# A change to a kernel

A Trainium2 kernel in raw Bass. Each change is traced through the code before it is run; then its result is given, and at the end why.

## The inputs

From the reference program:

~~~python
kernel_name = 'mk_macaron_d1_jaxref_r8_d07b52'
~~~

The reference program's inputs, by name, type and shape:

~~~text
L0_attn_x: float32 [4, 1024, 128]
L0_attn_w_qkv: float32 [128, 384]
L0_attn_w_proj: float32 [128, 128]
L0_ffn_router_w: float32 [128, 14]
L0_ffn_rms_w: float32 [14, 128]
L0_ffn_w1: float32 [14, 128, 256]
L0_ffn_w2: float32 [14, 256, 128]
L0_ffn_rms_w_s: float32 [2, 128]
L0_ffn_w1_s: float32 [2, 128, 256]
L0_ffn_w2_s: float32 [2, 256, 128]
~~~

## The kernel

This version passes the check below. Parts that the changes do not touch are left out, as marked.

~~~python
import math
from contextlib import ExitStack
import concourse.bass as bass
import numpy as np
from concourse import mybir
from concourse.alu_op_type import AluOpType as ALU
F32 = mybir.dt.float32
BF16 = mybir.dt.bfloat16
U32 = mybir.dt.uint32
I32 = mybir.dt.int32
ACT = mybir.ActivationFunctionType
AXX = mybir.AxisListType.X
P = 128
BATCH, SEQ, D = 4, 1024, 128
HEADS, DH = 16, 8
HID = 256
E_ROUTED, E_SHARED = 14, 2
EXPERTS = E_ROUTED + E_SHARED
LN_EPS, RMS_EPS, GATE_EPS = 1e-5, 1.1920929e-07, 1e-9
TILES = BATCH * SEQ // P
BT = SEQ // P
CT = 4
CHUNK = CT * P
# ... lines 24 to 30 stand in the diff
GC = CHUNKS // GROUPS
TOP_K = 2
RTILES = (TOP_K * GT * P + E_ROUTED * (P - 1)) // P
PAIRS = (RTILES + 1) // 2
RTILES = 2 * PAIRS
RS = 16
UNROLL = 4
LOOPS = (5, 2)
ROUTED = GROUPS * PAIRS
BLOCK = 4
BLOCKS = GT // BLOCK
MOVES = TOP_K * GT
MOVE_SEMS = 2
SCATTERS, GATHERS = (0, 1, 4, 5), (2, 3, 6, 7)
GH = 4
UNITS = HEADS // GH
PARTS = 3
TERMS = PARTS * PARTS * DH
PASS1_ROWS = TERMS + PARTS
PASS2_ROWS = PASS1_ROWS + PARTS
HALF = 512
VW = DH + 1
# ... lines 53 to 57 left out
def first_pass_banks():
    banks = []
    for it in range(BT):
        if it >= 4:
            banks += [([(h, it, 0, HALF)], 0) for h in range(GH)]
        width = P * (it % 4 + 1)
        each = {1: 4, 2: 2, 3: 1, 4: 1}[it % 4 + 1]
        for h0 in range(0, GH, each):
# ... lines 66 to 72 left out
assert sum(BANKS_IN) == NB
# ... lines 74 to 81 left out
BODY_STEPS = ([(0, 0, s) for s in range(TURN, NS)] + [(0, g, s) for g in range(1, UNITS) for s in range(NS)]
# ... lines 83 to 99 left out
NEXT_BATCHS = ("xn0", "xn1", "q0", "q1", "k0", "k1", "v0", "v1")
START = [(0, 0, 0, n) for n in (*NEXT_BATCHS, "max")]
USES = [(db, g, s, n) for db, g, s in BODY_STEPS for n in uses_at(g, s)]
USES_LAST = [(db, g, s, n) for db, g, s in LAST_STEPS for n in uses_at(g, s)
             if n not in NEXT_BATCHS and (g, s, n) != (UNITS - 1, 8, "max")]
END = [(1, 0, 1, "o1"), (1, 0, 2, "att0"), (1, 0, 3, "att1"), (1, 0, 4, "proj0"), (1, 0, 5, "proj1")]
def numbered(uses, g, s, db=0):
    return [(i, n) for i, (d, ug, us, n) in enumerate(uses) if (d, ug, us) == (db, g, s)]
SHARED_FIRST = NH
# ... lines 109 to 125 stand in the diff
STATS_AT = [7, 8, 9, 10]
NORM_TILES = BT // len(STATS_AT)
NORMED_IN = [3, 3, 2]
def build(nc, x, x_rows, w_qkv, w_proj, router_w, rms_w, w1, w2, rms_w_s, w1_s, w2_s, alibi, out):
    ctx = ExitStack()
    with ctx:
        def sb(name, shape, dt=F32):
            return ctx.enter_context(nc.sbuf_tensor(name, shape, dt))
        def sem(name):
            return ctx.enter_context(nc.semaphore(name))
        xs = sb("xs", [P, TILES, D])
        w12 = sb("w12", [P, EXPERTS, 2 * HID])
        w1s = w12[:, :, 0:HID]
        w2s = w12[:, :, HID:2 * HID].rearrange("p e (c d) -> p e c d", d=D)
        wr = sb("wr", [P, E_ROUTED])
        rms_rows = sb("rms_rows", [EXPERTS, D])
        rms_cols = sb("rms_cols", [P, EXPERTS])
        wqkv = sb("wqkv", [P, 3 * D])
        wproj = sb("wproj", [P, D])
# ... lines 145 to 158 left out
        xT2 = [sb(f"xT{i}", [P, CHUNK]) for i in range(2)]
        work = sb("work", [P, 2 * RING, CHUNK])
        th = [work[:, i, :] for i in range(RING)]
        uu = [work[:, RING + i, :] for i in range(RING)]
        mx8 = sb("mx8", [P, GT, 8])
        ix8 = sb("ix8", [P, GT, 8], U32)
        ixf = sb("ixf", [P, GT, TOP_K])
        chosen = sb("chosen", [P, E_ROUTED, GT], BF16)
        posf = sb("posf", [P, TOP_K, GT])
        pos = [sb(f"pos{i}", [P, TOP_K, GT], U32) for i in range(GROUPS)]
# ... lines 169 to 174 left out
        gates = [sb(f"gates{i}", [P, TOP_K, GT]) for i in range(GROUPS)]
        xld = [sb(f"xld{i}", [P, 2, D]) for i in range(2)]
        xTp = [sb(f"xTp{i}", [P, 2 * P]) for i in range(2)]
        ysb = [sb(f"ysb{i}", [P, 2, D]) for i in range(2)]
# ... lines 179 to 188 left out
        def table(*dims, rows=P):
            at = taken[0]
            taken[0] += int(np.prod(dims))
            assert taken[0] <= 4 * SEQ
            flat = region_a[0:rows, :, :].rearrange("p a n -> p (a n)")[:, at:taken[0]]
# ... lines 194 to 199 left out
        hot = table(TOP_K, GT, E_ROUTED)
        seen = table(E_ROUTED, GT)
        rank = table(E_ROUTED, GT)
        picked = table(TOP_K, GT, E_ROUTED)
        more_than = table(E_ROUTED, GT)
        ended = table(RTILES, E_ROUTED, rows=1)
        xn = region_a[:, 0, :].rearrange("p (t d) -> p t d", d=D)
# ... lines 207 to 209 left out
        att = region_b[:, 0, :].rearrange("p (t d) -> p t d", d=D)
        attT = region_b[:, 1, :]
        rest = region_b[:, 2, :]
        vst = region_b[:, 3, :].rearrange("p (t d) -> p t d", d=D)
        xh = region_b.rearrange("p a (t d) -> p (a t) d", d=D)
        def xh_tile(t):
            return xh[:, (t + GT) % TILES, :]
        got = [region.rearrange("p a (k t d) -> p (a k t) d", d=D, k=2).rearrange(
            "p (k t) d -> p k t d", k=TOP_K) for region in (region_a, region_c)]
        def got_rows(f, r, k, t):
            if f == 0 and r == 0:
                return xh[:, GT * (1 - t // BT) + BT * k + t % BT, :]
            return got[r][:, k, t, :]
        more_xT = region_a.rearrange("p a n -> p (a n)")[:, taken[0]:taken[0] + 2 * CHUNK]
        assert taken[0] + 2 * CHUNK <= 4 * SEQ
        w12c = [region_c[:, i, :].rearrange("p (a f) -> p a f", a=2) for i in range(UNROLL)]
        qp = sb("qp", [P, PARTS, SEQ], BF16)
        kp_f = sb("kp", [P, PARTS * SEQ // 2])
        kp = kp_f[:, :].bitcast(BF16).rearrange("p (c n) -> p c n", n=SEQ)
        vaug = sb("vaug", [P, BT, HEADS, VW])
        oT = [sb(f"oT{i}", [P, HALF]) for i in range(2)]
        xT = [xT2[0][:, :], xT2[1][:, :], more_xT[:, 0:CHUNK], more_xT[:, CHUNK:2 * CHUNK],
              kp_f[:, 0:CHUNK], kp_f[:, CHUNK:2 * CHUNK], oT[0][:, :], oT[1][:, :]]
        late_rows = region_c[:, :, :].rearrange("p a n -> p (a n)").bitcast(BF16).rearrange(
            "p (a h n) -> p a h n", a=2, h=GH)[0:PASS2_ROWS]
        qs = [sb(f"qs{g}", [PASS2_ROWS, GH, SEQ], BF16) for g in range(UNITS - 1)] + [late_rows[:, 0]]
        ks = [sb(f"ks{g}", [PASS2_ROWS, GH, SEQ], BF16) for g in range(UNITS - 1)] + [late_rows[:, 1]]
        ONES_ROWS = 16 * 2 * (UNITS - 1)
        pT = [[work[:, 4 * i + 2 * j:4 * i + 2 * j + 2, :] for j in range(2)] for i in range(2)]
        nmax = [sb(f"nmax{i}", [P, GH, BT]) for i in range(2)]
        nmax1 = sb("nmax_late_keys", [P, GH, 4])
        mrest = sb("mrest", [GH * BT, P])
        mp = sb("mp", [GH * BT, PARTS, P], BF16)
        rden = sb("rden", [P, 4, GH])
        al = kp_f[:, 0:SEQ]
        al_rest = vaug[:, :, :, :].rearrange("p t h c -> p (t h c)")[:, 0:SEQ]
        ap = qp
        sorted_x = [nc.dram_tensor(f"sorted_x{i}", [RTILES * P, D], F32, kind="Internal").ap()
                    for i in range(GROUPS)]
        sorted_y = [nc.dram_tensor(f"sorted_y{i}", [RTILES * P, D], F32, kind="Internal").ap()
                    for i in range(GROUPS)]
        q_scr = nc.dram_tensor("q_scr", [5, DH, HEADS, SEQ], BF16, kind="Internal").ap()
        k_scr = nc.dram_tensor("k_scr", [PARTS, DH, HEADS, SEQ], BF16, kind="Internal").ap()
        a_scr = nc.dram_tensor("a_scr", [PARTS, HEADS, SEQ], BF16, kind="Internal").ap()
        m_scr = nc.dram_tensor("m_scr", [2, PARTS, GH, BT, P], BF16, kind="Internal").ap()
        banks = ctx.enter_context(nc.psum_tensor("banks", [P, 8, 512], F32))
        ps_h = [banks[:, i, :] for i in range(RING)]
        ps_y = [banks[:, 4 + i, :] for i in range(2)]
# ... lines 258 to 263 left out
        ps_o = banks[:, 6, :]
# ... lines 265 to 277 left out
        ffn = []
        for f in range(2):
# ... lines 280 to 293 left out
            o.acc = sem(f"f{f}_shared_added")
# ... lines 295 to 304 left out
            ffn.append(o)
# ... lines 306 to 319 left out
        s_pw = sem("a_parts_written")
        s_rows = [sem(f"a_rows_loaded{g}") for g in range(UNITS)]
# ... lines 322 to 332 left out
        s_oz = sem("a_output_bank_zeroed")
# ... lines 334 to 336 left out
        def _(sp):
            def load_batch(b):
                sp.dma_start(xs[:, b * BT:(b + 1) * BT, :], x[:, b * BT:(b + 1) * BT, :]).then_inc(s_x[b], 16)
            sp.dma_start(al[0:HEADS, :], alibi).then_inc(s_al, 16)
            for b in range(GT // BT):
                load_batch(b)
            for dst, src in ((wr[:, :], router_w),
# ... lines 344 to 347 left out
                sp.dma_start(dst, src).then_inc(s_wsh, 16)
            for b in range(GT // BT, BATCH):
                load_batch(b)
            def fill(i):
                for at in range(0, RTILES, TILES):
                    n = min(TILES, RTILES - at)
                    sp.dma_start(sorted_x[i][at * P:(at + n) * P, :], x_rows[0:n * P, :]).then_inc(s_fill[i], 16)
            fill(0)
            for dst, src in ((w1s[:, 0:E_ROUTED, :], w1.rearrange("e d f -> d e f")),
                             *[(w2s[:, 0:E_ROUTED, c, :], w2[:, c * P:(c + 1) * P, :].rearrange(
                                 "e p d -> p e d")) for c in range(2)]):
                sp.dma_start(dst, src).then_inc(s_wrt, 16)
            fill(1)
            for dst, src in ((wqkv[:, :], w_qkv), (wproj[:, :], w_proj)):
                sp.dma_start(dst, src).then_inc(s_wat, 16)
            def constant_rows():
                sp.wait_ge(s_c, 1)
                for g in range(UNITS - 1):
                    for rows in (qs[g][TERMS:PASS1_ROWS], ks[g][PASS1_ROWS:PASS2_ROWS]):
                        sp.dma_start(rows.rearrange("p h (c n) -> p (h c) n", n=P),
                                     onesb[0:PARTS, :].unsqueeze(1).to_broadcast([PARTS, GH * BT, P])
                                     ).then_inc(s_ones, 16)
            def write_bias():
                sp.wait_ge(s_alp, 1)
                sp.dma_start(a_scr.rearrange("c h n -> h c n"), ap[0:HEADS, :, :]).then_inc(s_alw, 16)
                sp.wait_ge(s_alw, 16)
                for g in range(UNITS - 1):
                    bias_rows(g)
# ... lines 376 to 395 stand in the diff
                sp.dma_start(m_scr[g % 2].rearrange("c h t p -> (h t) c p"), mp[:, :, :]).then_inc(s_mw, 16)
                sp.wait_ge(s_mw, 16 * u + 16)
                sp.dma_start(qs[g][PASS1_ROWS:PASS2_ROWS, :, :],
                             m_scr[g % 2].rearrange("c h t p -> c h (t p)")).then_inc(s_mrow, 16)
            def rows_of(b, g, before):
                sp.wait_ge(s_pv, 2 + (before * UNITS + g + 1) * NS)
                load_rows(g)
            def pairs(f):
                o = ffn[f]
                def load(r, i, k):
                    q0 = r * PAIRS + k
                    if k >= 2 or r:
                        sp.wait_ge(o.pt, UNROLL * i + q0 - 1)
                    rows = sorted_x[r].rearrange("(j t p) d -> j p t d", p=P, t=2)
                    sp.dma_start(xld[q0 % 2][:, :, :], rows[bass.ds(UNROLL * i + k, 1)].rearrange(
                        "j p t d -> (j p) t d")).then_inc(o.xl[q0 % 2], 16)
                for r in range(GROUPS):
                    for s, count in moved(MOVES * SCATTERS[GROUPS * f + r], MOVES):
                        sp.wait_ge(s, count)
                    load(r, 0, 0)
                    load(r, 0, 1)
                    with sp.Fori(0, LOOPS[r]) as i:
                        for k in range(UNROLL):
                            load(r, i, k + 2)
                    for k in range(UNROLL * LOOPS[r] + 2, PAIRS):
                        load(r, 0, k)
# ... lines 422 to 429 stand in the diff
            sp.wait_ge(s_ones, ONES_ROWS)
            for rows in (qs[UNITS - 1][TERMS:PASS1_ROWS], ks[UNITS - 1][PASS1_ROWS:PASS2_ROWS]):
                sp.dma_start(rows, ks[0][PASS1_ROWS:PASS2_ROWS, :, :]).then_inc(s_alr, 16)
            bias_rows(UNITS - 1)
            load_rows(UNITS - 1)
            with sp.Fori(0, BATCH - 1) as b:
                max_rows(b, 1)
                max_rows(b, 2)
                write_parts(b + 1)
# ... lines 439 to 444 left out
            for g in range(1, UNITS):
                max_rows(BATCH - 1, g)
            pairs(1)
            for t in range(0, TILES, BLOCK):
                sp.wait_ge(ffn[1].add, t // BLOCK + 1)
                sp.dma_start(out[:, t:t + BLOCK, :], xs[:, t:t + BLOCK, :]).then_inc(s_out, 16)
            sp.wait_ge(s_out, 16 * (TILES // BLOCK))
        @block.gpsimd
        def _(pool):
# ... lines 454 to 482 left out
            def powers(t0, n, rms):
                v = slice(t0, t0 + n)
                w = slice(0, n)
# ... lines 486 to 503 left out
            def ffn_norms(f):
                o = ffn[f]
                for b in range(BATCH):
# ... lines 507 to 513 left out
                    for c in range(b * BT // CT, (b + 1) * BT // CT):
                        for t in range(c * CT, (c + 1) * CT):
# ... lines 516 to 518 left out
            def scatter(f, r):
                o = ffn[f]
                pool.wait_ge(o.pos, r + 1)
                pool.wait_ge(s_fill[r], 16 * -(-RTILES // TILES))
                for t in range(GT):
                    for k in range(TOP_K):
                        n = MOVES * SCATTERS[GROUPS * f + r] + TOP_K * t + k
# ... lines 526 to 530 left out
            def gather(f, r, first=0, end=MOVES):
                o = ffn[f]
# ... lines 533 to 535 left out
                for t in range(GT):
                    for k in range(TOP_K):
                        if not first <= TOP_K * t + k < end:
                            continue
                        n = MOVES * GATHERS[GROUPS * f + r] + TOP_K * t + k
# ... lines 541 to 545 left out
            def split(src, parts, tmp, n):
                nc.gpsimd.tensor_tensor(parts[:n, 0, :], src[:n, :], one[:n, :].to_broadcast([n, SEQ]), ALU.mult)
                pool.drain()
                nc.gpsimd.tensor_tensor(tmp[:n, :], src[:n, :], parts[:n, 0, :], ALU.subtract)
# ... lines 550 to 553 left out
            def values(b):
                v = vst[:, :, :].rearrange("p t (h d) -> p t h d", d=DH)
                for jt in range(BT):
                    if not isinstance(b, int):
                        pool.wait_ge(s_pv, 2 + b * UNITS * NS - (BT - 1 - jt))
                    nc.gpsimd.tensor_tensor(vaug[:, jt, :, 0:DH], v[:, jt, :, :],
                                            one[:, :].unsqueeze(2).to_broadcast([P, HEADS, DH]),
# ... lines 561 to 565 left out
            def make_parts(b, base, names):
                at = {n: i for i, (_, _, _, n) in enumerate(names)}
                pool.wait_ge(s_free, base + at["q1"] + 2)
                pool.wait_ge(s_pw, 128 * b)
# ... lines 570 to 578 left out
            nc.gpsimd.memset(vaug[:, :, :, DH:VW], 1.0)
# ... lines 580 to 586 left out
            with pool.Fori(0, BATCH - 1) as b:
                norm(b + 1)
                make_parts(b + 1, len(START) + b * len(USES), USES)
                pool.wait_ge(s_free, 2 + len(START) + b * len(USES) + [u[3] for u in USES].index("v1"))
# ... lines 591 to 597 left out
        def _(act):
            def transposed(f, i):
                o = ffn[f]
                act.wait_ge(o.xt, i + 1)
                nc.scalar.activation(xT[i], ps_t[i % 2], ACT.Copy).then_inc(o.xts, 1)
            def exps(f, r):
                act.wait_ge(ffn[f].lgs, r + 1)
                nc.scalar.activation(ex[:, :, :], below[:, :, :], ACT.Exp).then_inc(ffn[f].ex, 1)
            def run_ffn(f, prologue=False):
                o = ffn[f]
                shared = SHARED_OF[f]
                late, late_units = shared + ROUTED, NH * CHUNKS - shared
                def tanh(n):
                    act.wait_ge(o.h, n + 1)
                    nc.scalar.activation(th[n % RING], ps_h[n % RING], ACT.Tanh, scale=0.5).then_inc(o.t, 1)
# ... lines 613 to 615 left out
                for c in range(GC, CHUNKS):
                    transposed(f, c)
                for n in range(SHARED_FIRST, shared):
# ... lines 619 to 621 left out
                def bring(r, i, k):
                    q0 = r * PAIRS + k
                    act.wait_ge(o.pt, UNROLL * i + q0 + 1)
                    act.wait_ge(o.h, shared + UNROLL * i + q0 - 1)
                    nc.scalar.activation(xTp[q0 % 2][:, :], ps_tp[q0 % 2][:, 0:2 * P],
                                         ACT.Copy).then_inc(o.pe, 1)
                def pair_tanh(r, i, k):
                    q0 = r * PAIRS + k
                    act.wait_ge(o.h, shared + UNROLL * i + q0 + 1)
                    nc.scalar.activation(th[q0 % 2], ps_h[q0 % 2], ACT.Tanh, scale=0.5).then_inc(o.t, 1)
                def out_rows(r, i, k):
                    q0 = r * PAIRS + k
                    act.wait_ge(o.used, RING + shared + UNROLL * i + q0 + 1)
                    act.wait_ge(o.ys[q0 % 2], 16 * (UNROLL // 2 * i + q0 // 2 + 1))
                    nc.scalar.activation(ysb[q0 % 2].rearrange("p t d -> p (t d)"),
                                         ps_y[q0 % 2][:, 0:2 * D], ACT.Copy).then_inc(o.ye, 1)
                def store(r, i, k):
                    q0 = r * PAIRS + k
                    act.wait_ge(o.ye, 2 + UNROLL * i + q0 + 1)
                    rows = sorted_y[r].rearrange("(j t p) d -> j p t d", p=P, t=2)
                    act.dma_start(rows[bass.ds(UNROLL * i + k, 1)].rearrange("j p t d -> (j p) t d"),
                                  ysb[q0 % 2][:, :, :]).then_inc(o.ys[q0 % 2], 16)
                for r in range(GROUPS):
# ... lines 645 to 654 left out
                    for k in range(UNROLL * LOOPS[r], PAIRS):
# ... lines 656 to 661 left out
                        if prologue and r == GROUPS - 1 and k in PROLOGUE_PAIRS:
                            use(None, 0, PROLOGUE_PAIRS.index(k), START[PROLOGUE_PAIRS.index(k)][3])
                for m in range(late_units):
                    tanh(late + m)
# ... lines 666 to 668 left out
            def use(b, base, i, name):
# ... lines 670 to 672 left out
                cols = slice(j * 512, (j + 1) * 512)
# ... lines 674 to 680 left out
                elif name[:-1] == "q":
                    ins = nc.scalar.activation(qf[:, cols], ps_m, ACT.Copy, scale=DH ** -0.5)
# ... lines 683 to 690 left out
            def output(u, ih):
                act.wait_ge(s_pv, 2 + u * NS + LAST_OF_HALF[ih] + 1)
                nc.scalar.activation(oT[ih][:, :], ps_o, ACT.Copy).then_inc(s_ot, 1)
            def steps(b0, span, uses):
                base = len(START) + b0 * len(USES)
                before = []
                for db, g, s in span:
                    b = b0 + db
                    u = b * UNITS + g
# ... lines 700 to 720 left out
            run_ffn(0, True)
# ... lines 722 to 725 left out
            output(BATCH * UNITS - 1, 1)
# ... lines 727 to 730 left out
            run_ffn(1)
        @block.vector
        def _(dve):
            for f in range(2):
                dve.drain().then_inc(ffn[f].u, RING)
                dve.drain().then_inc(ffn[f].used, RING)
                dve.drain().then_inc(ffn[f].ye, 2)
                for i in range(2):
                    dve.drain().then_inc(ffn[f].ys[i], 16)
# ... lines 740 to 753 left out
            def batch_stats(f, b):
                statistics(b * BT, BT, b * BT)
                dve.drain().then_inc(ffn[f].mv, 1)
            def chunk_normed(f, c):
                b = c * CT // BT
                dve.wait_ge(ffn[f].rr, b + 1 if b < POOLS_BATCH else b)
                for t in range(c * CT, (c + 1) * CT):
                    nc.vector.tensor_scalar(xh_tile(t), xs[:, t, :], mv[:, t, 0:1], rr[:, t:t + 1],
                                            ALU.subtract, ALU.mult)
                dve.drain().then_inc(ffn[f].xh, 1)
            def add_part(f, r, i):
                j, k = i // TOP_K, i % TOP_K
                for s, count in moved(MOVES * GATHERS[GROUPS * f + r] + TOP_K * BLOCK * j, TOP_K * BLOCK):
                    dve.wait_ge(s, count)
                dve.drain()
                for t in range(BLOCK * j, BLOCK * (j + 1)):
                    rows = xs[:, r * GT + t, :]
                    nc.vector.scalar_tensor_tensor(rows, got_rows(f, r, k, t), gates[r][:, k, t:t + 1],
                                                   rows, ALU.mult, ALU.add)
                if k == TOP_K - 1:
                    dve.drain().then_inc(ffn[f].add, 1)
            def run_ffn(f, prologue=False):
                o = ffn[f]
                shared = SHARED_OF[f]
                late, late_units = shared + ROUTED, NH * CHUNKS - shared
                def by_tile(a):
                    return a.rearrange("p e t -> p t e")
                def choose(r, part):
# ... lines 782 to 806 left out
                    if part == 4:
                        dve.drain()
                        nc.vector.tensor_copy(ixf[:, :, :], ix8[:, :, 0:TOP_K])
                        dve.drain()
                        for j in range(TOP_K):
# ... lines 812 to 820 left out
                def place(r, part):
# ... lines 822 to 844 left out
                    if part == 2:
# ... lines 846 to 852 left out
                        for j in range(TOP_K):
# ... lines 854 to 873 left out
                        nc.vector.reciprocal(gates[r][:, 0, :], esum[:, :])
                        dve.drain()
                        nc.vector.tensor_tensor(gates[r][:, 1, :], gates[r][:, 0, :], ex[:, :, E_ROUTED],
                                                ALU.mult)
                def activations(n, slot):
                    dve.wait_ge(o.t, n + 1)
                    nc.vector.scalar_tensor_tensor(uu[slot], th[slot], 1.0, ps_h[slot],
                                                   ALU.add, ALU.mult).then_inc(o.u, 1)
                def add_shared(c, n):
# ... lines 883 to 889 stand in the diff
                    activations(n, n % RING)
                choose(0, 0)
                for n in range(SHARED_FIRST):
                    choose(0, n + 1)
                    shared_activations(n)
                for part in range(5):
                    place(0, part)
                add_shared(0, SHARED_FIRST)
                for c in range(POOLS_CHUNKS.stop, CHUNKS):
                    chunk_normed(f, c)
                for n in range(SHARED_FIRST, shared):
                    if n in CHOOSE_AT:
                        choose(1, CHOOSE_AT.index(n))
                    if n in PLACE_AT:
                        place(1, PLACE_AT.index(n))
                    if f == 0 and n == SCALE_FROM:
                        dve.wait_ge(s_wrt, 48)
                    shared_activations(n)
                    if f == 0 and n >= SCALE_FROM:
                        scale_weights(range(2 * (n - SCALE_FROM), min(2 * (n - SCALE_FROM + 1), E_ROUTED)))
                    if n % NH == 1 and n // NH > 1:
                        add_shared(n // NH - 1, (n // NH) * NH)
                add_shared(shared // NH - 1, shared)
                def pair_weights(r, i, k):
# ... lines 914 to 917 left out
                    dve.wait_ge(o.used, RING + shared + UNROLL * i + q0 - UNROLL + 1)
                    for a in range(2):
                        last = nc.vector.tensor_copy(w12c[q0 % UNROLL][:, a:a + 1, :],
                                                     w12[:, bass.ds(es[a], 1), :])
                    last.then_inc(o.w1, 1)
                def pair_activations(r, i, k):
                    q0 = r * PAIRS + k
                    dve.wait_ge(o.used, RING + shared + UNROLL * i + q0 - 1)
                    activations(shared + UNROLL * i + q0, q0 % 2)
                for r in range(GROUPS):
# ... lines 928 to 933 left out
                    for k in range(UNROLL * LOOPS[r], PAIRS):
                        pair_activations(r, 0, k)
                        if k + UNROLL - 1 < PAIRS:
                            pair_weights(r, 0, k + UNROLL - 1)
                        if r == GROUPS - 1:
                            for i in range(len(ADD_AT[f])):
                                if ADD_AT[f][i] == k:
                                    add_part(f, 0, i)
                        if prologue and r == GROUPS - 1 and k in STATS_PAIRS:
                            at = STATS_PAIRS.index(k) * BT // len(STATS_PAIRS)
                            statistics(at, BT // len(STATS_PAIRS), at)
                            if k == STATS_PAIRS[-1]:
# ... lines 946 to 965 stand in the diff
            def normed(b, first=0, n=BT):
                if first == 0:
                    dve.wait_ge(s_rr, b + 1)
                for t in range(first, first + n):
                    nc.vector.tensor_scalar(xn[:, t, :], xs[:, bass.ds(b * BT + t, 1), :],
                                            mv[:, t, 0:1], rstd[:, t:t + 1], ALU.subtract, ALU.mult)
                if first + n == BT:
                    dve.drain().then_inc(s_xn, 1)
            def reduce_bank(u, parity, n):
                pieces, half = BANKS[n]
                h0, it, _, w = pieces[0]
                dst = (nmax1[:, h0:h0 + len(pieces), it - 4] if half
                       else nmax[parity][:, h0:h0 + len(pieces), it])
                dve.wait_ge(s_b1, u * NB + n + 1)
                nc.vector.tensor_reduce(
                    dst, ps_1[n % 2][:, 0:len(pieces) * w].rearrange("p (h j) -> p h j", j=w),
# ... lines 982 to 987 left out
            def use(b, base, i, g, name, u_next):
# ... lines 989 to 991 left out
                if name == "max":
                    if u_next is not None:
                        dve.wait_ge(s_mw, 16 * u_next)
                    m = ps_m[0:GH * BT, 0:P]
# ... lines 996 to 1003 left out
                elif name[0] == "o":
                    ih = int(name[1])
                    gg = g if ih == 0 else (g - 1) % UNITS
                    v = ps_m.rearrange("p (t h c) -> p t h c", t=4, h=GH)
                    nc.vector.reciprocal(rden[:, :, :], v[:, :, :, DH])
                    dve.drain()
                    nc.vector.tensor_tensor(
                        att[:, 4 * ih:4 * ih + 4, gg * GH * DH:(gg + 1) * GH * DH
                            ].rearrange("p t (h d) -> p t h d", d=DH),
                        v[:, :, :, 0:DH], rden[:, :, :].unsqueeze(3).to_broadcast([P, 4, GH, DH]),
                        ALU.mult).then_inc(s_free, 1)
                else:
                    rows = xs[:, bass.ds(b * BT + 4 * int(name[-1]), 4), :]
                    nc.vector.tensor_tensor(rows, ps_m.rearrange("p (t d) -> p t d", t=4), rows,
                                            ALU.add).then_inc(s_free, 1)
            def first_parts(kind, part):
                src, parts = (qf, qp) if kind == "q" else (kf, kp)
                if part == 0:
                    if kind == "q":
                        dve.wait_ge(s_alw, 16)
                    dve.wait_ge(s_free, [u[3] for u in START].index(kind + "1") + 2)
                    nc.vector.tensor_copy(parts[:, 0, :], src[:, :])
                if part == 1:
                    nc.vector.tensor_tensor(rest[:, :], src[:, :], parts[:, 0, :], ALU.subtract)
# ... lines 1028 to 1034 left out
            def steps(b0, span, uses, last=False):
                base = len(START) + b0 * len(USES)
                before = []
                for db, g, s in span:
                    b = b0 + db
                    u = b * UNITS + g
                    banks_now, ahead = banks_at(s)
                    if last and g + ahead >= UNITS:
# ... lines 1043 to 1049 left out
                    if g == 0 and s in STATS_AT and not last:
                        at = STATS_AT.index(s) * NORM_TILES
# ... lines 1052 to 1054 left out
                    if g == 1 and s < len(NORMED_IN) and not last:
                        normed(b + 1, sum(NORMED_IN[:s]), NORMED_IN[s])
                    for i in range(TOP_K * BLOCKS):
                        if not uses and s == STEPS_ADD_AT[i]:
                            add_part(0, 1, i)
                    if last and g == 1 and s == 0:
                        batch_stats(1, 0)
                        batch_stats(1, 1)
                    if last and g == 2 and s < GC:
# ... lines 1064 to 1067 left out
                    if last and g == 3 and s == 0:
# ... lines 1069 to 1085 left out
            bias_parts()
            dve.wait_ge(s_rmsT, 1)
            dve.wait_ge(s_wsh, 16 * 6)
            nc.vector.tensor_copy(rms_cols[:, :], ps_t[0][:, 0:EXPERTS])
            dve.drain()
            scale_weights(range(E_ROUTED, EXPERTS))
            dve.drain().then_inc(s_wready, 1)
            for c in range(GC):
                chunk_normed(0, c)
            for b in range(GT // BT, BATCH):
# ... lines 1096 to 1109 stand in the diff
            steps(BATCH - 1, LAST_STEPS, USES_LAST, True)
            for i, (_, _, _, name) in enumerate(END):
                use(BATCH - 1, len(START) + (BATCH - 1) * len(USES) + len(USES_LAST), i, 0, name, None)
            dve.drain()
            batch_stats(1, BATCH - 1)
            run_ffn(1)
        @block.tensor
        def _(pe):
            mm = nc.tensor.matmul
            pe.wait_ge(s_id, 1)
# ... lines 1120 to 1123 left out
            def transposes(f, c):
                o = ffn[f]
# ... lines 1126 to 1131 left out
                for t in range(CT):
                    last = nc.tensor.transpose(ps_t[c % 2][:, t * P:(t + 1) * P],
                                               xh_tile(c * CT + t), ident[:, :])
                last.then_inc(o.xt, 1)
            def logits(f, c):
                pe.wait_ge(ffn[f].xts, c + 1)
                if c == GC:
                    pe.wait_ge(ffn[f].lgs, 1)
                for t in range(CT):
                    at = (c * CT + t) * RS
                    last = mm(ps_l[:, at:at + E_ROUTED], xT[c][:, t * P:(t + 1) * P],
                              wr[:, :], start=True, stop=True)
                last.then_inc(ffn[f].lg, 1)
# ... lines 1145 to 1150 left out
            def run_ffn(f, prologue=False):
                o = ffn[f]
                shared = SHARED_OF[f]
                late, late_units = shared + ROUTED, NH * CHUNKS - shared
                def hidden(n, x_from):
                    pe.wait_ge(o.u, n + 1)
                    e, half = HALVES[(n if n < shared else n - late) % NH]
                    mm(ps_h[n % RING], w1s[:, e, half * P:(half + 1) * P], x_from,
                       start=True, stop=True).then_inc(o.h, 1)
                def product(n):
                    m = n if n < shared else n - late + shared
# ... lines 1162 to 1172 stand in the diff
                    last.then_inc(o.used, 1)
                def ranks(r):
                    pe.wait_ge(o.cho, r + 1)
                    if r:
                        pe.wait_ge(o.pos, r)
                    c = chosen[:, :, :].rearrange("p e t -> p (e t)")
                    w = E_ROUTED * GT
                    mm(ps_r[:, 0:w], tri[:, :], c, start=True, stop=True)
                    mm(ps_r[:, 256:256 + w], onesb[:, :], c, start=True, stop=True).then_inc(o.cnt, 1)
# ... lines 1182 to 1184 left out
                for n in range(2):
                    hidden(n, xT[n // NH])
                for n in range(SHARED_FIRST):
                    if n + 2 < SHARED_FIRST:
                        hidden(n + 2, xT[(n + 2) // NH])
                    product(n)
                for c in range(GC, CHUNKS):
                    if c == RANKS_CHUNK[f]:
                        ranks(0)
                    if c == GC + 1:
                        pe.wait_ge(o.acc, 1)
# ... lines 1196 to 1198 left out
                logits(f, CHUNKS - 1)
                for n in range(SHARED_FIRST, SHARED_FIRST + 2):
                    hidden(n, xT[n // NH])
                for n in range(SHARED_FIRST, shared):
                    if n + 2 < shared:
                        hidden(n + 2, xT[(n + 2) // NH])
                    product(n)
                    if n == RANKS_AT:
                        ranks(1)
                def pair_transposes(r, i, k):
# ... lines 1209 to 1212 left out
                    for t in range(2):
                        last = nc.tensor.transpose(ps_tp[q0 % 2][:, t * P:(t + 1) * P], xld[q0 % 2][:, t, :],
                                                   ident[:, :])
                    last.then_inc(o.pt, 1)
                def pair_hidden(r, i, k):
# ... lines 1218 to 1220 left out
                    pe.wait_ge(o.u, RING + shared + UNROLL * i + q0 - 1)
                    for half in range(2):
                        for a in range(2):
                            at = (2 * half + a) * P
                            last = mm(ps_h[q0 % 2][:, at:at + P],
                                      w12c[q0 % UNROLL][:, a, half * P:(half + 1) * P],
                                      xTp[q0 % 2][:, a * P:(a + 1) * P], start=True, stop=True)
                    last.then_inc(o.h, 1)
                def pair_products(r, i, k):
                    q0 = r * PAIRS + k
                    pe.wait_ge(o.ye, UNROLL * i + q0 + 1)
                    pe.wait_ge(o.u, RING + shared + UNROLL * i + q0 + 1)
                    for a in range(2):
                        for half in range(2):
                            at = (2 * half + a) * P
                            last = mm(ps_y[q0 % 2][:, a * D:(a + 1) * D], uu[q0 % 2][:, at:at + P],
                                      w12c[q0 % UNROLL][:, a, HID + half * D:HID + (half + 1) * D],
                                      start=(half == 0), stop=(half == 1))
                    last.then_inc(o.used, 1)
# ... lines 1240 to 1242 left out
                pe.wait_ge(o.u, RING + shared)
                pe.wait_ge(o.acc, shared // NH)
                for r in range(GROUPS):
# ... lines 1246 to 1252 left out
                            pair_products(r, i, k)
                    for k in range(UNROLL * LOOPS[r], PAIRS):
                        if k + 2 < PAIRS:
                            pair_transposes(r, 0, k + 2)
                        if k + 1 < PAIRS:
                            pair_hidden(r, 0, k + 1)
                        elif r == GROUPS - 1:
                            hidden(late, xT[shared // NH])
                            hidden(late + 1, xT[shared // NH])
# ... lines 1262 to 1274 stand in the diff
                    pe.wait_ge(s_rows[g], 16 * 2 * PARTS * (b + 1))
                    if g == UNITS - 1:
                        pe.wait_ge(s_alr, 16 * (UNITS + 2))
                pe.wait_ge(s_red, u * NB + n + 1)
                for j, (h, it, j0, w) in enumerate(pieces):
                    dst = ps_1[n % 2][:, j * w:(j + 1) * w]
                    diagonal = j0 + w == (it + 1) * P
                    last = mm(dst, qs[g][0:PASS1_ROWS, h, it * P:(it + 1) * P],
                              ks[g][0:PASS1_ROWS, h, j0:j0 + w], start=True, stop=not diagonal)
                    if diagonal:
                        last = mm(dst[:, w - P:w], identb[:, :], maskb[:, :], start=False, stop=True)
                last.then_inc(s_b1, 1)
            def scores(u, g, s, pair):
                jt, i0, w, ih = STEPS[s]
                pe.wait_ge(s_e, u * 2 * NS + 2 * s + pair + 1)
                for j in range(2):
                    h = 2 * pair + j
                    diagonal = i0 == jt * P
                    last = mm(ps_s[pair][:, j, 0:w], ks[g][:, h, jt * P:(jt + 1) * P],
                              qs[g][:, h, i0:i0 + w], start=True, stop=not diagonal)
                    if diagonal:
                        last = mm(ps_s[pair][:, j, 0:P], maskb[:, :], identb[:, :], start=False, stop=True)
                last.then_inc(s_s, 1)
            def weigh(u, b, g, s):
# ... lines 1299 to 1304 left out
                for h in range(GH):
                    last = mm(ps_o[32 * h:32 * h + VW, i0 - HALF * ih:HALF],
                              vaug[:, jt, g * GH + h, :], pT[s % 2][h // 2][:, h % 2, 0:w],
                              start=(jt == 0), stop=(s == LAST_OF_HALF[ih]))
                last.then_inc(s_pv, 1)
            def use(b, base, i, name, u, g):
                kind, j = (name, 0) if name == "max" else (name[:-1], int(name[-1]))
                cols = slice(512 * j, 512 * (j + 1))
# ... lines 1313 to 1319 left out
                if kind in ("xn", "att"):
                    src = xn if kind == "xn" else att
                    for t in range(4):
                        last = nc.tensor.transpose(ps_m[:, t * P:(t + 1) * P], src[:, 4 * j + t, :],
                                                   ident[:, :])
                elif kind in ("q", "k"):
                    at = 0 if kind == "q" else D
                    last = mm(ps_m, wqkv[:, at:at + D], xnT[:, cols], start=True, stop=True)
                elif kind in ("v", "proj"):
                    src, w = (xnT, wqkv[:, 2 * D:]) if kind == "v" else (attT, wproj[:, :])
                    for t in range(4):
                        last = mm(ps_m[:, t * D:(t + 1) * D], src[:, (4 * j + t) * P:(4 * j + t + 1) * P], w,
                                  start=True, stop=True)
                elif kind == "max":
                    last = nc.tensor.transpose(ps_m[0:GH * BT, 0:P],
                                               nmax[g % 2][:, :, :].rearrange("p h t -> p (h t)"), ident[:, :])
                else:
                    for t in range(4):
                        last = nc.tensor.transpose(ps_m[:, t * P:(t + 1) * P], oT[j][:, t * P:(t + 1) * P],
                                                   ident[:, :])
                last.then_inc(s_use, 1)
            def steps(b0, span, uses, last=False):
                base = len(START) + b0 * len(USES)
                for db, g, s in span:
                    b = b0 + db
                    u = b * UNITS + g
                    s1, g1 = (s + 1, g) if s + 1 < NS else (0, (g + 1) % UNITS)
                    u1 = u if s + 1 < NS else u + 1
                    more = not (last and g == UNITS - 1 and s == NS - 1)
                    todo, ahead = banks_at(s)
                    if last and g + ahead >= UNITS:
                        todo = []
                    gb, bb = (g + ahead) % UNITS, b + (g + ahead) // UNITS
# ... lines 1353 to 1363 left out
                        first_pass(u + ahead, bb, gb, n)
                    for i, name in numbered(uses, g, s, db):
                        if name == "max":
                            use(0, base, i, name, u + 1, g + 1)
                        elif name in ("o0", "o1"):
                            use(0, base, i, name, u if name == "o0" else u - 1, 0)
                        else:
                            use(b + 1, base, i, name, 0, 0)
                    weigh(u, b, g, s)
# ... lines 1373 to 1391 stand in the diff
            with pe.Fori(0, BATCH - 1) as b:
                steps(b, BODY_STEPS, USES)
            steps(BATCH - 1, LAST_STEPS, USES_LAST, True)
            for i, (_, _, _, name) in enumerate(END):
                use(0, len(START) + (BATCH - 1) * len(USES) + len(USES_LAST), i, name,
                    BATCH * UNITS - 1, 0)
                if i == 0:
                    pe.wait_ge(s_red, 2 + BATCH * UNITS * NB)
                    pe.wait_ge(s_e, 2 + 2 * BATCH * UNITS * NS)
# ... lines 1401 to 1404 left out
            run_ffn(1)
def kernel(L0_attn_x, L0_attn_w_qkv, L0_attn_w_proj, L0_ffn_router_w, L0_ffn_rms_w, L0_ffn_w1,
# ... lines 1407 to 1422 left out
    out = nc.dram_tensor("out", (BATCH, SEQ, D), F32, kind="ExternalOutput").ap()
# ... lines 1424 to 1428 left out
~~~

## The check

Each version is built for the chip and then run in the instruction-level simulator with its race detector on. The run must end, and the outputs must be finite and agree with the reference within bounds. A version can fail by a data race, a semaphore race, a deadlock, NaN or inf, wrong values, a read of memory that it has not written, or a refusal by the build. The simulator fills memory that was never written with NaN and refuses most reads of bytes that still belong to an earlier tile.

## Change 1, to the kernel above

~~~diff
--- before.py
+++ after.py
@@ -24,7 +24,7 @@
 CHUNKS = TILES // CT
 HALVES = [(e, half) for e in range(E_ROUTED, EXPERTS) for half in range(2)]
 NH = len(HALVES)
-SHARED_OF = (NH * CHUNKS * 3 // 4, NH * CHUNKS // 2)
+SHARED_OF = (NH * CHUNKS // 2, NH * CHUNKS // 2)
 RING = 4
 GROUPS = 2
 GT = TILES // GROUPS
@@ -109,17 +109,22 @@
 CHOOSE_AT = [5, 6, 7, 8, 9]
 PLACE_AT = [11, 12, 13, 14, 15]
 EXPS_AT = 7
-SCALE_FROM = 16
+SCALE_FROM = 9
 RANKS_CHUNK = [4, 4]
 RANKS_AT = 9
-ADD_AT = ([9, 10, 13, 14], [8, 9, 12, 13, 15, 16, 18, 19])
+ADD_AT = ([9, 10, 14, 15], [9, 10, 15, 16, 21, 22])
 GATHER_FIRST = 22
-STATS_PAIRS = [15, 16]
+STATS_PAIRS = [16, 17]
 NORMED_AT = 18
 PROLOGUE_PAIRS = [19, 20, 21, 22]
 STEPS_ADD_AT = [0, 0, 1, 1, 2, 3, 4, 5]
 PROLOGUE_LATE = len(NEXT_BATCHS) - len(PROLOGUE_PAIRS)
-LATE_ADD_AT = [8, 9, 12, 13, 15]
+LATE_ADD_FIRST = [3, 4]
+LATE_ADD_AT = [8, 9, 15]
+HOLE_UNITS = 11
+UNIT_BANKS = [6, 12, 18, 24, 30]
+UNITS_AHEAD = 2
+assert HOLE_UNITS + len(UNIT_BANKS) == NH * CHUNKS - SHARED_OF[0]
 Q_PARTS_FROM, K_PARTS_FROM = 0, 3
 POOLS_BATCH = 2
 POOLS_CHUNKS = range(POOLS_BATCH * BT // CT, (POOLS_BATCH + 1) * BT // CT)
@@ -228,8 +233,8 @@
         kp = kp_f[:, :].bitcast(BF16).rearrange("p (c n) -> p c n", n=SEQ)
         vaug = sb("vaug", [P, BT, HEADS, VW])
         oT = [sb(f"oT{i}", [P, HALF]) for i in range(2)]
-        xT = [xT2[0][:, :], xT2[1][:, :], more_xT[:, 0:CHUNK], more_xT[:, CHUNK:2 * CHUNK],
-              kp_f[:, 0:CHUNK], kp_f[:, CHUNK:2 * CHUNK], oT[0][:, :], oT[1][:, :]]
+        xT = [kp_f[:, 0:CHUNK], kp_f[:, CHUNK:2 * CHUNK], more_xT[:, 0:CHUNK], more_xT[:, CHUNK:2 * CHUNK],
+              xT2[0][:, :], xT2[1][:, :], oT[0][:, :], oT[1][:, :]]
         late_rows = region_c[:, :, :].rearrange("p a n -> p (a n)").bitcast(BF16).rearrange(
             "p (a h n) -> p a h n", a=2, h=GH)[0:PASS2_ROWS]
         qs = [sb(f"qs{g}", [PASS2_ROWS, GH, SEQ], BF16) for g in range(UNITS - 1)] + [late_rows[:, 0]]
@@ -376,20 +381,28 @@
             def bias_rows(g):
                 sp.dma_start(ks[g][TERMS:PASS1_ROWS, :, :],
                              a_scr[:, g * GH:(g + 1) * GH, :]).then_inc(s_alr, 16)
-            def write_parts(b):
+            def write_queries(b):
                 sp.wait_ge(s_parts, 2 * b + 1)
                 for c in range(5):
                     sp.dma_start(q_scr[c].rearrange("d h n -> h d n"), qp[:, c % PARTS, :]).then_inc(s_pw, 16)
+            def write_keys(b):
                 sp.wait_ge(s_parts, 2 * b + 2)
                 for c in range(PARTS):
                     sp.dma_start(k_scr[c].rearrange("d h n -> h d n"), kp[:, c, :]).then_inc(s_pw, 16)
                 sp.wait_ge(s_pw, 128 * b + 128)
-            def load_rows(g):
+            def write_parts(b):
+                write_queries(b)
+                write_keys(b)
+            def load_block(g, a, dst, src):
+                rows = slice(a * PARTS * DH, (a + 1) * PARTS * DH)
+                sp.dma_start(dst[rows, :, :], src[:, :, g * GH:(g + 1) * GH, :].rearrange(
+                    "c d h n -> (c d) h n")).then_inc(s_rows[g], 16)
+            def load_rows(g, queries=True, keys=True):
                 for a in range(PARTS):
-                    rows = slice(a * PARTS * DH, (a + 1) * PARTS * DH)
-                    for dst, src in ((qs[g], q_scr[a:a + PARTS]), (ks[g], k_scr)):
-                        sp.dma_start(dst[rows, :, :], src[:, :, g * GH:(g + 1) * GH, :].rearrange(
-                            "c d h n -> (c d) h n")).then_inc(s_rows[g], 16)
+                    if queries:
+                        load_block(g, a, qs[g], q_scr[a:a + PARTS])
+                    if keys:
+                        load_block(g, a, ks[g], k_scr)
             def max_rows(b, g):
                 u = b * UNITS + g
                 sp.wait_ge(s_mp, u + 1)
@@ -422,8 +435,12 @@
             constant_rows()
             write_bias()
             pairs(0)
-            write_parts(0)
-            for g in range(UNITS - 1):
+            write_queries(0)
+            sp.wait_ge(s_pw, 16 * 5)
+            load_rows(0, keys=False)
+            write_keys(0)
+            load_rows(0, queries=False)
+            for g in range(1, UNITS - 1):
                 load_rows(g)
             max_rows(0, 0)
             sp.wait_ge(ffn[0].add, GROUPS * BLOCKS)
@@ -883,7 +900,8 @@
                     dve.drain()
                     dve.wait_ge(o.used, RING + n)
                     rows = xs[:, c * CT:(c + 1) * CT, :]
-                    nc.vector.scalar_tensor_tensor(rows, ps_y[0].rearrange("p (t d) -> p t d", t=CT), 0.25,
+                    summed = ps_o if f == 0 and n > late else ps_y[0]
+                    nc.vector.scalar_tensor_tensor(rows, summed.rearrange("p (t d) -> p t d", t=CT), 0.25,
                                                    rows, ALU.mult, ALU.add).then_inc(o.acc, 1)
                 def shared_activations(n):
                     dve.wait_ge(o.used, n + 1)
@@ -946,20 +964,29 @@
                                 dve.drain().then_inc(s_mv, 1)
                         if prologue and r == GROUPS - 1 and k == NORMED_AT:
                             normed(0)
-                for m in range(late_units):
+                def late_unit(m):
                     shared_activations(late + m)
-                    if m % NH == 1 and m >= NH:
+                    if m >= NH and m % NH == (1 if f or m < HOLE_UNITS else 0):
                         add_shared((shared + m) // NH - 1, late + m // NH * NH)
+                def finish():
+                    add_shared(CHUNKS - 1, late + late_units)
+                def add_rest():
+                    for i in range(len(ADD_AT[f]), TOP_K * BLOCKS):
+                        add_part(f, 0, i)
+                for m in range(late_units if f else HOLE_UNITS):
+                    late_unit(m)
                     if prologue:
                         for kind, first in (("q", Q_PARTS_FROM), ("k", K_PARTS_FROM)):
                             if first <= m < first + 4:
                                 first_parts(kind, m - first)
+                    if f and m in LATE_ADD_FIRST:
+                        add_part(f, 0, len(ADD_AT[f]) + LATE_ADD_FIRST.index(m))
                     for i in range(len(LATE_ADD_AT)):
                         if f and m == LATE_ADD_AT[i]:
                             add_part(f, 1, i)
-                add_shared(CHUNKS - 1, late + late_units)
-                for i in range(len(ADD_AT[f]), TOP_K * BLOCKS):
-                    add_part(f, 0, i)
+                if f == 0:
+                    return late_unit, finish, add_rest
+                finish()
                 if f:
                     for i in range(len(LATE_ADD_AT), TOP_K * BLOCKS):
                         add_part(f, 1, i)
@@ -1096,14 +1123,20 @@
                 dve.wait_ge(s_x[b], 16)
                 batch_stats(0, b)
             dve.wait_ge(s_c, 1)
-            run_ffn(0, True)
-            nc.vector.memset(ps_o, 0.0).then_inc(s_oz, 1)
+            late_unit, finish, add_rest = run_ffn(0, True)
             for n in range(NB):
                 reduce_bank(0, 0, n)
+                if n + UNITS_AHEAD in UNIT_BANKS:
+                    late_unit(HOLE_UNITS + UNIT_BANKS.index(n + UNITS_AHEAD))
+                if n == UNIT_BANKS[-1] + 1:
+                    finish()
+                    dve.drain()
+                    nc.vector.memset(ps_o, 0.0).then_inc(s_oz, 1)
             join_maxima(0)
             use(0, 0, len(START) - 1, 0, "max", None)
             for n in range(EARLY):
                 reduce_bank(1, 1, n)
+            add_rest()
             steps(0, FIRST_STEPS, [])
             with dve.Fori(0, BATCH - 1) as b:
                 steps(b, BODY_STEPS, USES)
@@ -1162,11 +1195,12 @@
                     c, (e, half) = m // NH, HALVES[m % NH]
                     if m % NH == 0 and c:
                         pe.wait_ge(o.acc, c)
-                    if n == late:
+                    if f and n == late:
                         pe.wait_ge(o.ye, 2 + ROUTED - 1)
                     pe.wait_ge(o.u, RING + n + 1)
+                    into = ps_o if f == 0 and n >= late else ps_y[0]
                     for t in range(CT):
-                        last = mm(ps_y[0][:, t * D:(t + 1) * D],
+                        last = mm(into[:, t * D:(t + 1) * D],
                                   uu[n % RING][:, t * P:(t + 1) * P], w2s[:, e, half, :],
                                   start=(m % NH == 0 and t == 0), stop=(m % NH == NH - 1),
                                   skip_group_check=True)
@@ -1262,13 +1296,16 @@
                         pair_products(r, 0, k)
                         if prologue and r == GROUPS - 1 and k in PROLOGUE_PAIRS:
                             use(0, 0, PROLOGUE_PAIRS.index(k), START[PROLOGUE_PAIRS.index(k)][3], 0, 0)
-                for m in range(late_units):
+                def late_unit(m):
+                    if m + 2 < late_units:
+                        hidden(late + m + 2, xT[(shared + m + 2) // NH])
+                    product(late + m)
+                for m in range(late_units if f else HOLE_UNITS):
                     if prologue and m < PROLOGUE_LATE:
                         i = len(PROLOGUE_PAIRS) + m
                         use(0, 0, i, START[i][3], 0, 0)
-                    if m + 2 < late_units:
-                        hidden(late + m + 2, xT[(shared + m + 2) // NH])
-                    product(late + m)
+                    late_unit(m)
+                return late_unit
             def first_pass(u, b, g, n):
                 pieces, half = BANKS[n]
                 if n == 0:
@@ -1373,19 +1410,20 @@
                     for n in todo[3:]:
                         first_pass(u + ahead, bb, gb, n)
             head(0)
-            run_ffn(0, True)
-            pe.wait_ge(s_oz, 1)
+            late_unit = run_ffn(0, True)
             pe.wait_ge(s_alr, 16 * (UNITS - 1))
             pe.wait_ge(s_ones, ONES_ROWS)
-            pe.wait_ge(ffn[0].acc, CHUNKS)
-            pe.wait_ge(ffn[0].u, RING + NH * CHUNKS + ROUTED)
             pe.wait_ge(ffn[0].ye, 2 + ROUTED)
             for n in range(NB):
                 first_pass(0, 0, 0, n)
+                if n in UNIT_BANKS:
+                    late_unit(HOLE_UNITS + UNIT_BANKS.index(n))
             use(0, 0, len(START) - 1, "max", 0, 0)
             for n in range(EARLY):
                 first_pass(1, 0, 1, n)
             pe.wait_ge(s_mrow, 16)
+            pe.wait_ge(s_oz, 1)
+            pe.wait_ge(ffn[0].u, RING + NH * CHUNKS + ROUTED)
             scores(0, 0, 0, 0)
             scores(0, 0, 0, 1)
             steps(0, FIRST_STEPS, [])
~~~

### Trace

1. Hunks in order.
- `SHARED_OF` becomes (16, 16): for f=0 `shared`=16, `late_units`=16. TILES=32, CHUNKS=8, NH=4, GT=16, RTILES=(4096+1778)//128=45→46, PAIRS=23, ROUTED=46, `late`=62.
- Constants: `SCALE_FROM`=9, new `ADD_AT`, `STATS_PAIRS`, `LATE_ADD_*`, `HOLE_UNITS`=11, `UNIT_BANKS`, and an assert.
- `xT`: chunks 0,1 move to `kp_f`, chunks 4,5 to `xT2`.
- SP: `write_parts` and `load_rows` are split; `s_pw`, `s_rows[0]`, `q_scr`, `k_scr`.
- DVE `add_shared`: reads `ps_o` (bank 6) for f=0, n>late.
- DVE late loop: units 11..15, `finish` and `add_rest` are deferred.
- DVE main: they are interleaved with `reduce_bank`; the `ps_o` memset moves.
- PE `product`: f=0 late units go into `ps_o`; the `o.ye` wait is dropped for f=0.
- PE late loop is split at 11.
- PE main: units run inside the first pass; the `s_oz` and `u` waits move, the `acc` wait is removed.

2. Counts. The assert gives 11+5 = 32−16, true. `scale_weights` for n=9..15 covers experts 0..13, as n=16..23 did. `CHOOSE_AT`, `PLACE_AT` and `RANKS_AT` lie below 16. For r=1 the tail runs k=8..22, so every `ADD_AT`, `STATS_PAIRS` and `PROLOGUE_PAIRS` entry is reached. For f=1 group 0: six parts from `ADD_AT`, parts 6 and 7 at m=3,4, eight in all; group 1: three, then five at the end. `finish` needs n=31, so NB≥32. Banks: it 0..3 give 1+2+4+4=11, it 4..7 give 16+11, NB=38. Closed.

3. SP split. `write_queries(0)` issues five DMAs on `s_pw`; `sp.wait_ge(s_pw, 16 * 5)` comes before any key DMA is issued, so 80 means all five landed. `write_keys(0)` ends with the wait for 128. `s_rows[0]` gets six increments, 96, matching `16 * 2 * PARTS * (b + 1)`. No mixed count arises.

4. `xT` swap. Does the write of `kp` hit live chunks? Late units for f=0 now read `xT[4..7]` = `xT2`, `oT`; `kp` is written at m=3..6 while `kp_f` holds chunks 0,1, last read in the early shared phase, which DVE has seen end through `o.used`. `oT` is read by `hidden(late+m+2)` up to m+2=15, and ACT writes it after `s_pv`, a later PE instruction. Is `al` (`kp_f[:, 0:SEQ]`) still in use when ACT writes `xT[0]`? DVE runs `bias_parts()` before `chunk_normed(0, 0)`, whose `drain().then_inc(xh)` precedes the transposes; ACT waits `o.xt`. The DVE reads are ordered. For f=1, `xT[0]` overwrites `kp` after `write_parts(3)`; SP waited `s_pw` there before loading rows that PE awaited by `s_rows`. The timing of those f=1 transposes is left out.

5. `add_shared` calls, f=0. m=5: c=4, n=66. m=9: c=5, n=70. m=12: c=6, n=74. `finish`: c=7, n=78. The early calls have n≤16 and read `ps_y[0]`. `o.used` reaches RING+n after `product(n−1)`. At DVE m=12, `RING+74` needs `product(73)`, unit 11, on PE after bank 6. DVE runs unit 11 after reduce 4, unit 12 after reduce 10, so it is met. PE `product(74)` (m=28, c=7) waits `acc`≥7: early phase gives chunks 0 (`SHARED_FIRST`), 1 (n=9), 2 (n=13), 3 (final), then 4, 5, 6 make 7. `product(66)` waits 5, given at DVE m=5; `product(70)` waits 6, given at m=9, whose activation needs `hidden(71)`, issued at PE m=7. No cycle.

6. Deferred units. PE `late_unit(11)` after bank 6: `hidden(75)` waits `u`≥76, that is activation 71 (u = 4+72), done. `product(73)` waits u≥78, activation 73, DVE after reduce 4. It needs tanh 73, `hidden(73)` at PE m=9, and `o.used`≥74, which is `product(69)`. DVE unit 13 (n=75) after reduce 16, unit 14 after 22, unit 15 after 28; `hidden(76)` after bank 12, `hidden(77)` after bank 18. All are earlier on PE. `finish` after reduce 31 needs `product(77)` after bank 30; PE bank 31 needs reduce 29 only. No deadlock here.

7. ACT is not in the diff: `for m in range(late_units): tanh(late + m)` now runs to m=15, finishing after PE bank 18. Lines 666–668 place the late prologue uses (k1-side, v0, v1: `PROLOGUE_LATE`=4, START[4..7] = k0, k1, v0, v1) and are left out; if inside the loop at m<4 they precede it, as DVE's `first_parts("k")` at m=3 requires. ACT work after `run_ffn(0)` (lines 722–725) is left out; the first pass itself uses only PE and DVE.

8. Banks. `ps_h` is banks 0..3, `ps_y` 4,5, `ps_o` 6; `ps_1`, `ps_m`, `ps_s`, `ps_tp` are left out. The old waits before the first pass (`acc`, `u`, `ye`) and the kept `ye` wait fit `ps_1` on banks 4,5; the `u` wait moved before `scores` fits `ps_s` on 0..3. `pT` aliases `work`, and ACT writes it only after `scores`, behind `s_oz`, which follows `finish` and so `product(77)`. `product(62)` writes bank 6 with waits `acc`≥4 and u≥67 only. Earlier users of bank 6 in the pair phase could be `ps_tp`: ACT's last `bring` precedes `tanh(62)` on ACT, which leads to activation 62. `pair_hidden(22)` read `xTp` after `o.pe`, so PE has seen the last `bring` complete. `start=True` on t=0 clears the bank's bits, so the other column groups overwrite; the Trainium skill, "PSUM — Partial Sum Buffer", gives this as the idiom of one `first_mm` with disjoint columns. The memset follows `finish` with `dve.drain()`. Closed as far as printed.

9. `add_rest` moved after the EARLY reduces. It reads `got_rows(0, 0, k, t)` for parts 4..7, t=8..15: `xh[:, GT*(1−1) + 8k + t%8]` = `xh` tiles 0..15 = `region_b[:,0]` and `[:,1]`, `att` and `attT`. `att` is first written by DVE in the steps, later in DVE order, behind the `dve.drain()` that follows the `reciprocal` in `use`; `attT` later by ACT. `rest` and `vst` (tiles 16..31) hold t<8, parts 0..3, added by k=15, before `first_parts` and v0. The rows written are `xs` tiles 8..15, batch 1. Late `add_shared` writes chunks 4..7, tiles 16..31, so no clash; `add_part` drains first. Batch 1 statistics come in the steps, later.

10. `o.add` counts. f=0: parts 1,3 give 2; `add_rest` gives 4; group 1 gives 8 in `FIRST_STEPS`. SP waits `add`≥8 after `max_rows(0, 0)`, and PE's `s_mrow` wait needs only that. PE `first_pass(1,0,1,n)` needs `s_rows[1]`, loaded before. Pool's gather for group 1 (lines 533–535) is left out; if it waited on `add`≥4 it is delayed, not blocked, since `add_rest` depends only on gather 0. For f=1 the output waits `add` in order: group 0 parts end at m=4, before group 1 at m=8, so counts 1..4 map to tiles 0..15, whose shared sums are done. Group 1 blocks: part 1 at m=9 gives `add`=5, tiles 16..19, chunk 4 added at m=5, drained. Part 3 comes after `finish`. Ordered.

11. Is `hidden(late)` safe with `shared`=16? It waits u≥63 and writes `ps_h[2]`, after `pair_hidden(22)` has waited `o.pe` for the last `bring`; f=1 has these exact numbers. `late+1`→`ps_h[3]`. With the `ye` wait dropped, `ps_y[0]` is not written by late products for f=0, so nothing is lost.

12. Weighing. No printed line shows a fault. The riskiest new access is DVE's read of `ps_o` against PE's next accumulation, closed by `dve.wait_ge(o.used, RING + n)` and `pe.wait_ge(o.acc, c)`, and the memset by `pe.wait_ge(s_oz, 1)` before `scores`. Residual risk lies in the unseen bank map and pool waits. A pass is forecast.

Verdict before the run: it passes the check (chance of passing: 66 in 100).

### Result

The version passed the check. It also gave the right result on a Trainium2 chip.

## Why change 1 passed

A near version failed with a data race:

~~~text
RaceCondition: Single-core race (core 0)
WRITE(kp) without proper synchronization with prior op READ(kp) which is PE instruction #652, but this WRITE is only synchronized with PE instructions through #651.
Prior Instruction I-8773 :  PE Matmult wait:S[f0_act_ready]>=69 out=[dt.float32@banks_set:[[4096, 128], [1, 512]]] in=[dt.float32@kp_set+512:[[1536, 128], [1, 512]], dt.float32@w12_set+7680:[[8192, 128], [1, 128]]] start_tensor_calc=True stop_tensor_calc=True tile_size=(128, 128) tile_position=(0, 0)  update:S[f0_hidden]++1
Current Instruction I-5147 : DVE TensorCopy out=[dt.bfloat16@kp_set+1024:[[3072, 128], [1, 1024]]] in=[dt.float32@region_b_set+2048:[[4096, 128], [1, 1024]]] 
~~~

From that version to this one:

~~~diff
--- before.py
+++ after.py
@@ -234,6 +234,6 @@
         vaug = sb("vaug", [P, BT, HEADS, VW])
         oT = [sb(f"oT{i}", [P, HALF]) for i in range(2)]
-        xT = [xT2[0][:, :], xT2[1][:, :], more_xT[:, 0:CHUNK], more_xT[:, CHUNK:2 * CHUNK],
-              kp_f[:, 0:CHUNK], kp_f[:, CHUNK:2 * CHUNK], oT[0][:, :], oT[1][:, :]]
+        xT = [kp_f[:, 0:CHUNK], kp_f[:, CHUNK:2 * CHUNK], more_xT[:, 0:CHUNK], more_xT[:, CHUNK:2 * CHUNK],
+              xT2[0][:, :], xT2[1][:, :], oT[0][:, :], oT[1][:, :]]
         late_rows = region_c[:, :, :].rearrange("p a n -> p (a n)").bitcast(BF16).rearrange(
             "p (a h n) -> p a h n", a=2, h=GH)[0:PASS2_ROWS]
@@ -967,5 +967,5 @@
                 def late_unit(m):
                     shared_activations(late + m)
-                    if m % NH == 1 and m >= NH:
+                    if m >= NH and m % NH == (1 if f or m < HOLE_UNITS else 0):
                         add_shared((shared + m) // NH - 1, late + m // NH * NH)
                 def finish():
~~~

The weakest place is the aliasing of `xT` onto `kp_f`. With `shared`=16 for f=0, the late `hidden` calls read `xT[4]` to `xT[7]` while DVE fills `kp` in `first_parts("k", ...)` at m=3..6. In the kernel above `shared` was 24, the late units read only `xT[6]` and `xT[7]` (`oT`), and `kp_f` was dead by then.

The near version kept chunks 4 and 5 in `kp_f`. I-8773 waits `f0_act_ready>=69`, so it is `hidden(68)`, reading `xT[5]` at `kp_set+512`. I-5147 writes bf16 elements from `kp_set+1024`, that is `kp[:, 1, :]`, the same bytes. It is likely the part at m=5, whose body is left out: `add_shared(4, 66)` there waits `o.used` ≥ 70, through `product(65)`, and `hidden(68)` is the next PE instruction, which fits #651 and #652.

The line `xT = [kp_f[:, 0:CHUNK], kp_f[:, CHUNK:2 * CHUNK], ...` closes it. Chunks 0 and 1 are last read by `hidden(7)`, and DVE's `add_shared(shared // NH - 1, shared)` waits `o.used` ≥ 20, through `product(15)`, before any write of `kp`. The other line that differs only moves `add_shared(6, 74)` for f=0 from m=13 to m=12; it changes nothing before m=12 and has no part in this race.

The rule is in the Trainium skill, "Trainium Architecture — The Big Picture": engines run in parallel and only a semaphore orders them. A buffer may be overwritten only after a wait that covers its last reader on the other engine.

The trace in hindsight. Step 4 decided it: the late units read `xT2` and `oT`, and `kp_f` holds only chunks 0 and 1 when `kp` is written. Step 12 ranked the `ps_o` read as the riskiest access; the near version's run points to the `kp_f` alias instead. Left-out lines carried step 4 (`bias_parts`, the f=1 transposes), step 6 (the starting count of `s_red`), step 7 (ACT's late uses), step 8 (the banks of `ps_1`, `ps_s`, `ps_tp`) and step 10 (the waits of `gather`). The pass settles these for the simulator: no race, deadlock or wrong value. The chip run separately gave the right result.

To carry over. When a change defers work to a later phase, list every aliased buffer that the deferred instructions read, and check that each new writer of those bytes waits on a count that covers the last deferred read.
